# A graph network: maximum edge convolution followed by three graph convolutions

A Trainium2 kernel in raw Bass, and a series of changes to it. Each change is traced through the code, then its result is given.

The vector engine sorts the 400000 edges as packed keys with a sorting network, while the tensor engine turns key banks through PSUM and the scalar engine copies the odd banks back. The gpsimd engine then gathers message rows, and the vector engine's `tensor_tensor_scan` takes a segmented maximum whose rows go to `d_rows`, from which the last row of each node is gathered into `EX`. Three graph convolutions follow on one of two paths chosen by `flag`: a general path that reloads, sorts and scans the edges again, and an `Else` path that multiplies feature blocks by the edge counts stored in `d_count`. All order between engines and DMAs comes from counting semaphores, several of which start with `CREDIT` = 8 so that loop thresholds stay positive.

## The inputs

The reference program's inputs, by name, type and shape:

~~~text
x: float32 [12500, 64]
src: int32 [400000]
dst: int32 [400000]
L0_gnn_W1: float32 [128, 128]
L0_gnn_b1: float32 [128]
L0_gnn_W2: float32 [128, 64]
L0_gnn_b2: float32 [64]
L1_gnn_W1: float32 [64, 64]
L1_gnn_b1: float32 [64]
L1_gnn_W2: float32 [64, 64]
L1_gnn_b2: float32 [64]
~~~

## The kernel

This version passes the check below. Parts that the changes do not touch are left out, as marked.

~~~python
import concourse.bass as bass
from concourse import mybir
from contextlib import ExitStack
P = 128
N_NODES, CH, HID = 12500, 64, 128
N_EDGES = 400000
NBLK = -(-N_NODES // P)
LAST = N_NODES - (NBLK - 1) * P
NC = NBLK * CH
LOGW = 12
W = 1 << LOGW
SORTED = P * W
NODE_BITS = 14
LOW = (1 << NODE_BITS) - 1
REAL = 0x20000000
PAD = 0x30000000
TILES = 16
NCH = -(-N_EDGES // (P * TILES))
NCH += NCH % 2
NT = NCH * TILES
HALF = TILES // 2
GROUPS = TILES // 4
CREDIT = 8
BIG = 1.5e38
PAD_VALUE = 2.0 ** -31
EPS = 1e-5
DB = 256
NDB = NBLK * P // DB
BUCKETS = NBLK * NDB
BCOLS = -(-BUCKETS // P)
MOST = P
MOST_SAME = 16
SB = 7
SRC_GROUP = 14
PARTS = [9, 9] + [8] * 10
SPLIT = 2048.0
PAIRS = NBLK // 2
PPI = 7
SIGNS = 8
def gnn(nc, x, src, dst, w1, b1, w2, b2, cw1, cb1, cw2, cb2, out):
    f32, bf16, i32, f16 = mybir.dt.float32, mybir.dt.bfloat16, mybir.dt.int32, mybir.dt.float16
    ALU, ACT, AX = mybir.AluOpType, mybir.ActivationFunctionType, mybir.AxisListType
    ctx = ExitStack()
    with ctx:
        def sb(name, shape, dt):
            return ctx.enter_context(nc.sbuf_tensor(name, shape, dt))
        def sem(name):
            return ctx.enter_context(nc.semaphore(name))
        def dram(name, shape, dt):
            return nc.dram_tensor(name, shape, dt, kind="Internal").ap()
        d_a = dram("table_a", (NBLK * P, HID), f32)
        d_b = dram("table_b", (NBLK * P, HID), f32)
        d_h = dram("table_h", (NBLK * P, CH), f32)
        d_keys = dram("sorted_keys", (SORTED // CH, CH), f32)
        d_sub = dram("sub_heads", (P, CH), f32)
        d_head = dram("heads", (P, 1), f32)
        d_last = dram("last_keys", (P, 1), f32)
        d_keep = dram("keep", (1, SORTED), bf16)
        d_pen = dram("penalty", (1, SORTED), bf16)
        d_rows = dram("scan_rows", (NT * P, CH), f32)
        d_count = dram("edge_counts", (NDB, P, NBLK * DB // 2), bf16)
        X = sb("X", [P, NC], f32)
        NE = N_EDGES // P
        EX = sb("EX", [P, NC], f32)
        HP = sb("HP", [P, NC], f32)
        arena = sb("arena", [P, 2 * W], f32)
        keyb = [arena[:, 0:W], arena[:, W:2 * W]]
        TMP = arena[:, 0:NC]
        U = sb("U", [P, 15872], f32)
        idx_lo = U[:, 0:NT].bitcast(i32)
        idx_hi = U[:, NT:2 * NT].bitcast(i32)
        at = 2 * NT
# ... lines 73 to 85 left out
        CT = max(PARTS) * SB * DB // 4
# ... lines 87 to 96 left out
        R = sb("R", [P, 2, 512], f32)
        S = sb("S", [CH, 2, 512], f32)
# ... lines 99 to 140 left out
        ones_b = sb("ones_b", [P, 1], bf16)
        ones_c = sb("ones_c", [P, 1], f32)
        zrow = sb("zrow", [1, P], bf16)
        orow = sb("orow", [1, 512], bf16)
        join = sb("join", [P, CH], f32)
        fl = sb("fl", [P, 4], f32)
        flag = sb("flag", [1, 1], i32)
        top = sb("top", [P, 1], f32)
        row1 = sb("row1", [1, P], f32)
        one1 = sb("one1", [1, 1], f32)
        expo = sb("expo", [P, 1], i32)
        scale = sb("scale", [P, 1], f32)
        unscale = sb("unscale", [P, 1], f32)
        mu = sb("mu", [P, NBLK], f32)
        sd = sb("sd", [P, NBLK], f32)
        ps = ctx.enter_context(nc.psum_tensor("ps", [P, 8, 512], f32))
        psf = ps[:, :, :].rearrange("p b n -> p (b n)")
        cleared, made, setup_done = sem("cleared"), sem("constants_made"), sem("setup_done")
        ld_x, ld_e, ld_w, ld_cw = sem("x_loaded"), sem("edges_loaded"), sem("weights_loaded"), sem("conv_weights_loaded")
        e_copied = sem("edges_copied")
        staged, t_turned, t_evac, t_proj, t_copied, t_stored = (sem(n) for n in (
            "nodes_staged", "nodes_turned", "turned_copied", "projected", "projection_copied", "tables_stored"))
        turn_in, turned, odd_copied = sem("keys_to_turn"), sem("keys_turned"), sem("odd_banks_copied")
        heads_ready, masks_ready = sem("heads_ready"), sem("masks_ready")
        keys_out, back_in, masks_out = sem("keys_stored"), sem("heads_loaded"), sem("masks_stored")
        rows1_chosen, rows2_chosen, counts_ready, shifted = (sem(n) for n in (
            "sub_head_rows_chosen", "key_rows_chosen", "counts_ready", "counts_shifted"))
        g_sub, g_key, order_done = sem("sub_heads_gathered"), sem("key_rows_gathered"), sem("order_done")
        gath = [[sem(f"message_rows_gathered_{k}_{h}") for h in range(2)] for k in range(2)]
        gath_cv = [[sem(f"feature_rows_gathered_{k}_{h}") for h in range(2)] for k in range(2)]
        staged_idx = sem("indices_staged")
        t_ready, relu_done, m_ready, scan_done, o_ready, out_copied, out_free = (sem(n) for n in (
            "messages_summed", "relu_done", "columns_ready", "scanned", "rows_turned", "rows_copied", "rows_stored"))
        msk_in = [sem("mask_loaded_0"), sem("mask_loaded_1")]
        outd = [sem("rows_out_0"), sem("rows_out_1")]
        h_staged = sem("conv_nodes_staged")
        g_end, h_ready, h_out = sem("ends_gathered"), sem("features_ready"), sem("features_stored")
        var_ready, deg_ready, rooted = sem("variance_ready"), sem("degree_ready"), sem("rooted")
        shifted_down, exped, sum_ready, logged, out_ready = (sem(n) for n in (
            "logits_shifted", "exponentiated", "sum_ready", "logarithm_done", "output_ready"))
        stored = sem("output_stored")
        flag_in, flag_ready = sem("overflows_found"), sem("path_chosen")
        starts_ready, g_pairs, b_shifted, b_turned, b_copied, b_ready = (sem(n) for n in (
            "bucket_rows_chosen", "bucket_rows_gathered", "buckets_aligned", "buckets_turned", "buckets_copied", "bucket_columns_ready"))
        cols_made = sem("bucket_numbers_made")
        hot_ready, count_ready, count_copied, count_free = (sem(n) for n in (
            "one_hots_ready", "counts_summed", "counts_copied", "counts_stored"))
        c_out = [sem(f"counts_out_{g}") for g in range(7)]
        deg_summed, degrees_done = sem("degrees_summed"), sem("degrees_done")
        top_ready, top_row, top_one, top_all = (sem(n) for n in (
            "partition_maxima", "maxima_turned", "maximum_found", "maximum_spread"))
        parts_ready, acc_ready, acc_copied, joined, sb_done = (sem(n) for n in (
            "parts_ready", "block_summed", "block_sums_copied", "block_joined", "block_done"))
        ct_in = [sem(f"counts_in_{k}") for k in range(3)]
        ct_used = sem("counts_used")
        passed = {e.engine: sem(f"passed_{n}") for n, e in (("sp", nc.sync), ("pool", nc.gpsimd), ("pe", nc.tensor), ("act", nc.scalar))}
        plan = [("both", L, 1 << d) for L in range(1, LOGW) for d in range(L - 1, -1, -1)]
        plan.append(("flip", LOGW, 0))
        plan += [("up", LOGW, 1 << d) for d in range(LOGW - 1, -1, -1)]
        for L in range(LOGW + 1, LOGW + 8):
            plan += [("flip", L, 0), ("turn", L, 0)]
            plan += [("up", L, 1 << d) for d in range(L - LOGW - 1, -1, -1)]
            plan.append(("turn", L, 0))
            plan += [("up", L, 1 << d) for d in range(LOGW - 1, -1, -1)]
        turn_from = [n % 2 for n, e in enumerate(plan) if e[0] == "turn"]
        KEY_BUF = len(plan) % 2
        NTURN = len(turn_from)
        TURNS = [0, NTURN + 1, 2 * NTURN + 1]
        QCOLS = [NBLK, BCOLS, NBLK]
        QUERIED = [0, NBLK, NBLK + BCOLS]
        STEPS = PAIRS // PPI
        by_tile = keyb[1 - KEY_BUF].rearrange("p (q f) -> p q f", q=P)
        def hold(eng, *waits):
            for signal, value in waits:
                eng.wait_ge(signal, value)
            eng.sem_inc(passed[eng.engine], 1)
        block = ctx.enter_context(nc.Block())
        @block.sync
        def _(sp):
            sp.wait_ge(cleared, 1)
            sp.dma_start(X[:, 0:(NBLK - 1) * CH].rearrange("p (c d) -> p c d", d=CH),
                         x[0:(NBLK - 1) * P, :].rearrange("(c p) d -> p c d", p=P)).then_inc(ld_x, 16)
            sp.dma_start(X[0:LAST, (NBLK - 1) * CH:NC], x[(NBLK - 1) * P:, :]).then_inc(ld_x, 16)
# ... lines 224 to 233 left out
            def load_edges():
                for n, e in enumerate((src, dst)):
                    sp.dma_start(EX[:, n * NE:(n + 1) * NE], e.rearrange("(p w) -> p w", p=P).bitcast(f32)).then_inc(ld_e, 16)
# ... lines 237 to 245 left out
            def sort_io(k):
                sp.wait_ge(heads_ready, k + 1)
                sp.dma_start(d_keys.rearrange("(p a) b -> p (a b)", p=P), keyb[KEY_BUF]).then_inc(keys_out, 16)
                sp.dma_start(d_sub, subh[:]).then_inc(keys_out, 16)
                sp.dma_start(d_head, subh[:, 0:1]).then_inc(keys_out, 16)
                sp.dma_start(d_last, keyb[KEY_BUF][:, W - 1:W]).then_inc(keys_out, 16)
                sp.wait_ge(keys_out, k * 64 + 64)
                sp.dma_start(headb[:], d_head.rearrange("p o -> (p o)").partition_broadcast(P)).then_inc(back_in, 16)
                if k == 1:
                    later = d_keys.rearrange("a b -> (a b)")[MOST_SAME:MOST_SAME + (P - 1) * W]
                    sp.dma_start(keyb[1 - KEY_BUF][0:P - 1, :], later.rearrange("(p w) -> p w", w=W)).then_inc(back_in, 16)
                else:
                    sp.dma_start(prevk[1:P, :], d_last[0:P - 1, :]).then_inc(back_in, 16)
                    sp.wait_ge(masks_ready, k // 2 + 1)
                    rows, t = (d_pen, pen) if k == 0 else (d_keep, keep)
                    sp.dma_start(rows.rearrange("o (p w) -> (o p) w", p=P), t).then_inc(masks_out, 16)
                    sp.wait_ge(masks_out, k // 2 * 16 + 16)
# ... lines 263 to 267 left out
            with sp.Fori(0, NDB, 1) as d:
                for g in range(7):
                    hold(sp, (count_copied, d * 49 + (g * 7 + 7 + CREDIT)))
                    half = SRC_GROUP * DB // 2
                    sp.dma_start(d_count[bass.ds(d, 1), :, g * half:(g + 1) * half].rearrange("o p n -> (o p) n"),
                                 ctile_out[:, g, :]).then_inc(c_out[g], 16)
                    if g:
                        sp.wait_ge(c_out[g - 1], d * 16 + 16)
                        sp.sem_inc(count_free, 1)
                sp.wait_ge(c_out[6], d * 16 + 16)
                sp.sem_inc(count_free, 1)
            def pass_io(mask_row, chunks_before):
                def load(c, k):
                    cols = mask_row[bass.ds(c * (TILES * P), TILES * P)]
                    sp.dma_start(msk[k], cols.partition_broadcast(CH)).then_inc(msk_in[k], 16)
                load(0, 0)
                load(1, 1)
                rows = d_rows.rearrange("(c p k) d -> c p (k d)", p=P, k=TILES)
                with sp.Fori(0, NCH // 2, 1) as i:
                    for k in range(2):
                        c = i * 2 + k
                        g = (chunks_before + c) * GROUPS
                        sp.wait_ge(scan_done, g + (CREDIT + GROUPS))
                        load(c + 2, k)
                        if k == 1:
                            sp.wait_ge(outd[0], (chunks_before + c + 1) * 8)
                            sp.sem_inc(out_free, 1)
                        sp.wait_ge(out_copied, g + (CREDIT + GROUPS))
                        sp.dma_start(rows[bass.ds(c, 1)].rearrange("o p n -> (o p) n"), outr[:, k, :]).then_inc(outd[k], 16)
                    sp.wait_ge(outd[1], (i * 2 + (chunks_before + 2)) * 8)
                    sp.sem_inc(out_free, 1)
                landed = (chunks_before + NCH) * 8 + (chunks_before + NCH) // NCH * 16
                if isinstance(landed, int):
                    sp.wait_ge(msk_in[0], landed)
                    sp.wait_ge(msk_in[1], landed)
                else:
                    hold(sp, (msk_in[0], landed), (msk_in[1], landed))
            sp.sem_inc(out_free, CREDIT)
            pass_io(d_pen[0, :], 0)
            sp.wait_ge(flag_ready, 1)
            general = sp.value_load(flag[0:1, 0:1])
            with sp.If(general > 0):
                load_edges()
                sort_io(2)
                with sp.Fori(0, 3, 1) as r:
                    sp.wait_ge(h_ready, r + 1)
                    sp.dma_start(d_h.rearrange("(c p) d -> p c d", p=P),
                                 HP[:, :].rearrange("p (c d) -> p c d", d=CH)).then_inc(h_out, 16)
                    pass_io(d_keep[0, :], (r + 1) * NCH)
            with sp.Else():
                sp.wait_ge(degrees_done, 1)
                NP = len(PARTS)
                with sp.Fori(0, 3, 1) as r, sp.Fori(0, NDB // SB, 1) as nb:
                    n = r * SB + nb
                    for a, width in enumerate(PARTS):
                        s0 = sum(PARTS[:a])
                        sp.wait_ge(ct_used, n * NP + (a - 2 + CREDIT))
                        row = d_count[bass.ds(nb * SB, SB), :, s0 * DB // 2:(s0 + width) * DB // 2]
                        sp.dma_start(ct_load[a % 3][:, 0:SB * width * DB // 2].rearrange("p (d n) -> p d n", d=SB),
                                     row.rearrange("d p n -> p d n")).then_inc(ct_in[a % 3], 16)
            sp.wait_ge(stored, 32)
        @block.gpsimd
        def _(pool):
            pool.wait_ge(cleared, 1)
            nc.gpsimd.iota(pcol[:], [[0, 1]], base=0, channel_multiplier=1).then_inc(made, 1)
            nc.gpsimd.iota(qi[:], [[P, NBLK]], base=0, channel_multiplier=1).then_inc(made, 1)
            nc.gpsimd.iota(qbi[:], [[P, BCOLS]], base=0, channel_multiplier=1).then_inc(made, 1)
            nc.gpsimd.iota(iota_i[:], [[1, DB]], base=0, channel_multiplier=0).then_inc(made, 1)
            for t, base, step in ((ident, 0, -1), (shift, 1, -1)):
                nc.gpsimd.affine_select(out=t[:], in_=t[:], compare_op=ALU.not_equal, fill=1.0, base=base,
                                        pattern=[[step, P]], channel_multiplier=1).then_inc(made, 1)
            nc.gpsimd.affine_select(out=wrap[:], in_=wrap[:], compare_op=ALU.not_equal, fill=1.0, base=-(P - 1),
                                    pattern=[[P, P]], channel_multiplier=1).then_inc(made, 1)
            for half, fill in ((0, 1.0), (1, 1.0 / SPLIT)):
                pool.wait_ge(made, 7 + half)
                nc.gpsimd.affine_select(out=join[:], in_=join[:], compare_op=ALU.not_equal, fill=fill, base=-half * CH,
                                        pattern=[[-1, CH]], channel_multiplier=1).then_inc(made, 1)
            def gather(dst, table, index, signal):
                nc.gpsimd.indirect_dma_start(dst, None, table, bass.IndirectOffsetOnAxis(ap=index, axis=0)).then_inc(signal, 16)
            def search_rows(k):
                pool.wait_ge(rows1_chosen, k + 1)
                pool.wait_ge(keys_out, k * 64 + 64)
                for c in range(QCOLS[k]):
                    gather(HP[:, c * CH:(c + 1) * CH], d_sub, i1[:, c:c + 1], g_sub)
                pool.wait_ge(rows2_chosen, k + 1)
                for c in range(QCOLS[k]):
                    gather(HP[:, c * CH:(c + 1) * CH], d_keys, i2[:, c:c + 1], g_key)
# ... lines 355 to 367 left out
            def pass_gather(chunks_before, lots, width, per):
                with pool.Fori(0, NCH // 2, 1) as i:
                    for k in range(2):
# ... lines 371 to 373 left out
                        for n in range(lots):
                            lst = (idx_lo[:, bass.ds(c * TILES, TILES)], idx_hi[:, bass.ds(c * TILES, TILES)])[n] \
                                if lots == 2 else idx_lo[:, bass.ds(c * TILES, TILES)]
                            nc.gpsimd.tensor_copy(stg[:, k, n * TILES:(n + 1) * TILES], lst).then_inc(staged_idx, 1)
                        hold(pool, (staged_idx, c * lots + (lots if lots == 2 else per)))
                        for t in range(TILES):
                            for n in range(lots):
# ... lines 381 to 384 left out
            def ends(passes):
                stored_rows = passes * NCH + CREDIT
                if isinstance(stored_rows, int):
                    pool.wait_ge(out_free, stored_rows)
                else:
                    hold(pool, (out_free, stored_rows))
                for c in range(NBLK):
                    gather(EX[:, c * CH:(c + 1) * CH], d_rows, endr[:, c:c + 1], g_end)
# ... lines 393 to 397 left out
            with pool.If(general > 0):
                search_rows(2)
                pool.wait_ge(order_done, 3)
                with pool.Fori(0, 3, 1) as r:
                    hold(pool, (h_out, r * 16 + 16))
                    pass_gather((r + 1) * NCH, 1, CH, r * NCH + (2 * NCH + 1))
                    ends(r + 2)
# ... lines 405 to 407 left out
        def _(act):
# ... lines 409 to 418 left out
            def odd_banks(k):
                for n in range(NTURN + (k != 1)):
                    for b in range(1, 8, 2):
                        act.wait_ge(turned, 8 * (TURNS[k] + n) + b + 1)
                        if n < NTURN:
                            dst_cols = keyb[1 - turn_from[n]][:, b * 512:(b + 1) * 512]
                            nc.scalar.copy(dst_cols, ps[:, b, :]).then_inc(odd_copied, 1)
                        else:
                            dst_cols = by_tile[:, :, 4 * b:4 * b + 4]
                            nc.scalar.copy(dst_cols, ps[:, b, :].rearrange("p (j q) -> p q j", j=4)).then_inc(odd_copied, 1)
# ... lines 429 to 436 left out
            with act.Fori(0, NDB, 1) as d:
                for g in range(7):
                    act.wait_ge(count_free, d * 7 + (g + 1 + CREDIT - 7))
                    for j in range(7):
                        hold(act, (count_ready, d * 49 + (g * 7 + j + 1 + CREDIT)))
                        nc.scalar.copy(ctile[:, g, j * 512:(j + 1) * 512], ps[:, j, :], saturate=False).then_inc(count_copied, 1)
            def copy_rows(c, k, g, before):
                G = (before + c) * GROUPS + g
                act.wait_ge(o_ready, G + (CREDIT + 1))
                if g == 0:
                    act.wait_ge(out_free, before + c + (CREDIT - 1))
                nc.scalar.copy(outr[:, k, g * 4 * CH:(g + 1) * 4 * CH], ps[:, 4 + g % 2, 0:4 * CH]).then_inc(out_copied, 1)
            act.sem_inc(relu_done, CREDIT)
            act.sem_inc(out_copied, CREDIT)
            with act.Fori(0, NCH // 2, 1) as i:
                for k in range(2):
                    c = i * 2 + k
                    for g in range(GROUPS + 2):
                        if g < GROUPS:
                            G = c * GROUPS + g
# ... lines 457 to 463 left out
            def copy_turned(r):
                with act.Fori(0, STEPS, 1) as k:
                    act.wait_ge(t_turned, r * STEPS + k + (STEPS + 1))
                    nc.scalar.copy(stageT[:], psf[:, 0:PPI * P]).then_inc(t_evac, 1)
# ... lines 468 to 499 left out
        def _(pe):
# ... lines 501 to 544 left out
            with pe.Fori(0, NDB, 1) as d:
                for g in range(7):
                    for j in range(7):
                        m = g * 7 + j
                        pe.wait_ge(hot_ready, d * 49 + (m + 1))
                        hold(pe, (count_copied, d * 49 + (m + 1 + CREDIT - 7)))
                        for u in range(2):
                            for half in range(2):
# ... lines 553 to 562 left out
            def sum_messages(c, k, g):
                G = c * GROUPS + g
                pe.wait_ge(relu_done, G + (CREDIT - 1))
                for t in range(4):
                    o = ps[:, g % 2, t * P:(t + 1) * P]
                    for n in range(2):
                        a = (k * 2 + n) * TILES * HID + (4 * g + t) * HID
                        last = nc.tensor.matmul(o, arena[:, a:a + HID], ident[:], start=n == 0, stop=n == 1)
                last.then_inc(t_ready, 1)
            def rows_back(c, g, before):
                G = (before + c) * GROUPS + g
                hold(pe, (scan_done, G + (CREDIT + 1)), (out_copied, G + (CREDIT - 1)))
                for t in range(4):
                    last = nc.tensor.transpose(ps[:, 4 + g % 2, t * CH:(t + 1) * CH], S[:, g % 2, t * P:(t + 1) * P],
                                               ident[0:CH, 0:CH])
                last.then_inc(o_ready, 1)
            with pe.Fori(0, NCH // 2, 1) as i:
                for k in range(2):
                    c = i * 2 + k
                    for g in range(GROUPS + 2):
# ... lines 583 to 586 left out
                        if 0 <= g - 1 < GROUPS:
                            G = c * GROUPS + g - 1
# ... lines 589 to 595 left out
            def project(r):
                with pe.Fori(0, STEPS, 1) as k:
                    pe.wait_ge(h_staged, r * STEPS + k + 1)
                    for j in range(PPI):
                        last = nc.tensor.transpose(psf[:, j * P:(j + 1) * P], stage[:, j * P:(j + 1) * P], ident[:])
                    last.then_inc(t_turned, 1)
                    pe.wait_ge(t_evac, r * STEPS + k + (STEPS + 1))
                    for j in range(PPI):
                        last = nc.tensor.matmul(psf[:, 1024 + j * P:1024 + (j + 1) * P], stageT[:, j * P:(j + 1) * P],
                                                w_cv[:, bass.ds(r * P, P)], start=True, stop=True)
                    last.then_inc(t_proj, 1)
            pe.wait_ge(flag_ready, 1)
            general = pe.value_load(flag[0:1, 0:1])
            with pe.If(general > 0):
                turns(2)
                pe.wait_ge(order_done, 3)
                with pe.Fori(0, 3, 1) as r:
                    project(r)
                    with pe.Fori(0, NCH // 2, 1) as i:
                        for k in range(2):
                            c = i * 2 + k
                            for g in range(GROUPS + 1):
                                if g in (0, GROUPS // 2):
                                    pe.wait_ge(gath_cv[k][g * 2 // GROUPS], (r * (NCH // 2) + i) * (16 * HALF) + 16 * HALF)
                                if g < GROUPS:
                                    G = ((r + 1) * NCH + c) * GROUPS + g
                                    hold(pe, (scan_done, G + (CREDIT - 1)))
                                    for t in range(4):
                                        a = k * TILES * CH + (4 * g + t) * CH
                                        last = nc.tensor.transpose(ps[0:CH, 2 + g % 2, t * P:(t + 1) * P],
                                                                   arena[:, a:a + CH], ident[:])
                                    last.then_inc(m_ready, 1)
                                if g >= 1:
                                    rows_back(c, g - 1, (r + 1) * NCH)
            with pe.Else():
                pe.sem_inc(ct_used, CREDIT)
                BANKS = [(b * 512, min(512, SB * DB - b * 512)) for b in range(-(-SB * DB // 512))]
                with pe.Fori(0, 3, 1) as r:
                    project(r)
                    pe.wait_ge(top_ready, r + 1)
                    nc.tensor.transpose(ps[0:1, 4, 0:P], top[:], ident[:]).then_inc(top_row, 1)
                    pe.wait_ge(top_one, r + 1)
                    nc.tensor.matmul(ps[:, 4, 0:1], ones1[:], one1[:], start=True, stop=True).then_inc(top_all, 1)
                    hold(pe, (parts_ready, r + 1))
                    with pe.Fori(0, NDB // SB, 1) as n:
                        m = r * SB + n
                        for b, (c0, width) in enumerate(BANKS):
                            nc.tensor.matmul(ps[:, b, 0:width], zrow[:], orow[:, 0:width], start=True, stop=False)
                        for a, lot in enumerate(PARTS):
                            hold(pe, (ct_in[a % 3], m * (16 * len(PARTS) // 3) + 16 * (a // 3 + 1)))
                            cv = ct[a % 3][:, 0:SB * lot * DB].rearrange("p (d n) -> p d n", d=SB)
                            for s0 in range(lot):
                                for b, (c0, width) in enumerate(BANKS):
                                    dsts = cv[:, c0 // DB:(c0 + width) // DB, s0 * DB:(s0 + 1) * DB]
                                    last = nc.tensor.matmul(ps[:, b, 0:width].rearrange("p (d n) -> p d n", n=DB),
                                                            parts[:, sum(PARTS[:a]) + s0, :], dsts, start=False, stop=False)
                            last.then_inc(ct_used, 1)
                        for b, (c0, width) in enumerate(BANKS):
                            last = nc.tensor.matmul(ps[:, b, 0:width], zrow[:], orow[:, 0:width], start=False, stop=True)
                        last.then_inc(acc_ready, 1)
                        pe.wait_ge(acc_copied, m + 1)
                        hold(pe, (sb_done, m + CREDIT))
                        for c in range(SB * DB // P):
                            last = nc.tensor.matmul(psf[:, 2048 + c * CH:2048 + (c + 1) * CH], sums[:, c * P:(c + 1) * P],
                                                    join[:], start=True, stop=True)
                        last.then_inc(joined, 1)
        @block.vector
        def _(dve):
            def bc_in(t, n=CH):
                return t[:, :, None].to_broadcast([P, NBLK, n])
            def bc_out(t):
                return t[:, None, :].to_broadcast([P, NBLK, CH])
            def nodes(t):
                return t[:, :].rearrange("p (c d) -> p c d", d=CH)
            for t in (X[:, (NBLK - 1) * CH:NC], w_ab[:], w_cv[:], b1r[:], ident[:], shift[:], wrap[:], cle[:],
                      prevk[:], S[:], join[:], zrow[:], fl[:]):
                nc.vector.memset(t, 0.0)
            for t in (orow, ones_b, ones_c):
                nc.vector.memset(t[:], 1.0)
            nc.vector.memset(ones1[:], 1.0).then_inc(cleared, 1)
            nc.vector.memset(low_cv[:], -2.0 * BIG)
            nc.vector.memset(sgn[:], 1.0)
            dve.drain()
            nc.vector.memset(low_cv[:, 1:2], 0.0)
            dve.wait_ge(made, 9)
            nc.vector.tensor_scalar(qi[:], qi[:], NODE_BITS, REAL | LOW, ALU.logical_shift_left, ALU.bitwise_or)
            nc.vector.tensor_scalar(qbi[:], qbi[:], 15, REAL, ALU.logical_shift_left, ALU.bitwise_or)
            nc.vector.tensor_copy(iota_r[:], iota_i[:])
            for j in range(SIGNS - 1):
                nc.vector.tensor_scalar(bit[:, j:j + 1], pcol[:], j, 1, ALU.logical_shift_right, ALU.bitwise_and)
            dve.drain()
            nc.vector.tensor_scalar(sgn[:, 0:SIGNS - 1], bit[:, 0:SIGNS - 1], -2.0, 1.0, ALU.mult, ALU.add)
            dve.drain()
            nc.vector.tensor_copy(flip[:, 0:1], sgn[:, 0:1])
            nc.vector.tensor_tensor(flip[:, 1:SIGNS], sgn[:, 0:SIGNS - 1], sgn[:, 1:SIGNS], ALU.mult)
            dve.wait_ge(ld_w, 128)
            for h in range(2):
                hs = slice(h * CH, (h + 1) * CH)
                nc.vector.tensor_copy(w_ab[hs, (2 + h) * P:(3 + h) * P], w1b[hs, :])
                last = nc.vector.tensor_tensor(w_ab[hs, h * P:(h + 1) * P], w_ab[hs, h * P:(h + 1) * P], w1b[hs, :],
                                               ALU.subtract)
            last.then_inc(setup_done, 1)
            def network_step(kind, L, d, a, b):
# ... lines 699 to 712 left out
            def pair_keys(k, upper, lower):
                key = kb_i[0]
                nc.vector.memset(key[:, NE:], PAD)
                dve.wait_ge(ld_e, k * 32 + 32)
                nc.vector.tensor_scalar(key[:, 0:NE], upper, NODE_BITS, REAL, ALU.logical_shift_left, ALU.bitwise_or)
                dve.drain()
                nc.vector.tensor_tensor(key[:, 0:NE], key[:, 0:NE], lower, ALU.bitwise_or)
                dve.drain()
# ... lines 721 to 738 left out
            def network(k):
                turn = 0
                for n, (kind, L, d) in enumerate(plan):
                    if kind == "turn":
                        for b in range(0, 8, 2):
                            dve.wait_ge(turned, 8 * (TURNS[k] + turn) + b + 1)
                            nc.vector.tensor_copy(keyb[(n + 1) % 2][:, b * 512:(b + 1) * 512], ps[:, b, :])
                        turn += 1
                        dve.wait_ge(odd_copied, 4 * (TURNS[k] + turn))
                    else:
                        last = network_step(kind, L, d, keyb[n % 2], keyb[(n + 1) % 2])
                        if n + 1 < len(plan) and plan[n + 1][0] == "turn":
                            last.then_inc(turn_in, 1)
                    dve.drain()
                nc.vector.tensor_copy(subh[:], keyb[KEY_BUF].rearrange("p (a b) -> p a b", b=CH)[:, :, 0]).then_inc(heads_ready, 1)
            def segments(k):
                ks, kf = keyb[KEY_BUF], kb_i[1 - KEY_BUF]
                nc.vector.tensor_scalar(kf, kb_i[KEY_BUF], NODE_BITS, None, ALU.logical_shift_right)
                dve.wait_ge(back_in, k * 32 + 32)
                nc.vector.tensor_scalar(prevh[:], prevk[:].bitcast(i32), NODE_BITS, None, ALU.logical_shift_right)
                dve.drain()
                nc.vector.tensor_tensor(keep[:, 1:W], kf[:, 1:W], kf[:, 0:W - 1], ALU.is_equal)
                nc.vector.tensor_tensor(keep[:, 0:1], kf[:, 0:1], prevh[:], ALU.is_equal).then_inc(turn_in, 1)
                dve.drain()
                nc.vector.tensor_scalar(pen[:, :], keep[:, :], 2 * BIG, -BIG, ALU.mult, ALU.add).then_inc(masks_ready, 1)
                for b in range(0, 8, 2):
                    dve.wait_ge(turned, 8 * (TURNS[k] + NTURN) + b + 1)
                    nc.vector.tensor_copy(by_tile[:, :, 4 * b:4 * b + 4], ps[:, b, :].rearrange("p (j q) -> p q j", j=4))
                dve.wait_ge(odd_copied, 4 * (TURNS[k] + NTURN + 1))
                dve.drain()
                nc.vector.tensor_scalar(idx_lo, kf[:, 0:NT], LOW, None, ALU.bitwise_and)
                nc.vector.tensor_scalar(idx_hi, kf[:, 0:NT], NODE_BITS, LOW, ALU.logical_shift_right, ALU.bitwise_and)
# ... lines 771 to 776 left out
                def bc(width):
                    return queries[:, :, None].to_broadcast([P, n, width])
# ... lines 779 to 840 left out
            dve.drain()
            nc.vector.tensor_scalar(fl[:, 1:2], fl[:, 1:2], float(MOST), None, ALU.is_gt)
            dve.drain()
            nc.vector.tensor_tensor(fl[:, 2:3], fl[:, 0:1], fl[:, 1:2], ALU.add).then_inc(flag_in, 1)
# ... lines 845 to 853 left out
            H = BCOLS // 2
# ... lines 855 to 874 left out
            NBC = BCOLS * P
# ... lines 876 to 904 left out
            def scans(before, op0, op1):
                with dve.Fori(0, NCH // 2, 1) as i:
                    for k in range(2):
                        dve.wait_ge(msk_in[k], (i * 2 + before + 2) * 8 + before // NCH * 16)
                        for g in range(GROUPS):
                            G = (i * 2 + before + k) * GROUPS + g
                            dve.wait_ge(m_ready, G + (CREDIT + 1))
                            dve.wait_ge(o_ready, G + (CREDIT - 1))
                            dve.wait_ge(scan_done, G + CREDIT)
                            nc.vector.tensor_tensor_scan(S[:, g % 2, :], msk[k][:, g * 512:(g + 1) * 512],
                                                         ps[0:CH, 2 + g % 2, :], S[:, 1 - g % 2, 511:512],
                                                         op0, op1).then_inc(scan_done, 1)
# ... lines 917 to 937 left out
            dve.drain()
            nc.vector.tensor_tensor(TMP, EX[:], EX[:], ALU.subtract)
            nc.vector.memset(HP[:], 0.0)
            dve.drain()
            nc.vector.tensor_scalar(TMP, TMP, 0.0, None, ALU.is_equal)
            dve.drain()
            nc.vector.tensor_tensor(nodes(TMP), nodes(TMP), bc_in(some), ALU.mult)
            dve.drain()
            nc.vector.copy_predicated(HP[:], TMP.bitcast(i32), EX[:])
            dve.drain()
            nc.vector.tensor_tensor(X[:], X[:], HP[:], ALU.add)
            dve.drain()
            layer_norm(X, 1)
            dve.drain()
            nc.vector.tensor_copy(EX[:], X[:])
            dve.drain()
            n2 = 2 * PPI
            def inverse_roots(degrees):
                nc.vector.tensor_scalar(e_deg[:], degrees[:], 1.0, 1e-12, ALU.add, ALU.max).then_inc(deg_ready, 1)
                dve.wait_ge(rooted, 2)
                nc.vector.reciprocal(dinv[:], dinv[:])
                dve.drain()
            def project(r):
                with dve.Fori(0, STEPS, 1) as k:
                    nc.vector.tensor_copy(stage[:], EX[:, bass.ds(k * (PPI * P), PPI * P)]).then_inc(h_staged, 1)
                    dve.wait_ge(t_proj, r * STEPS + k + (2 * STEPS + 1))
                    nc.vector.tensor_tensor(HP[:, bass.ds(k * (PPI * P), PPI * P)].rearrange("p (c d) -> p c d", d=CH),
                                            psf[:, 1024:1024 + PPI * P].rearrange("p (c d) -> p c d", d=CH),
                                            dinv[:, bass.ds(k * n2, n2)][:, :, None].to_broadcast([P, n2, CH]),
                                            ALU.mult)
                    dve.drain()
            def out_of(r, t, tv, n, inv):
                nc.vector.tensor_tensor(tv, tv, inv, ALU.mult)
                dve.drain()
                nc.vector.tensor_tensor(tv, tv, b_cv[:, bass.ds(r * CH, CH)][:, None, :].to_broadcast([P, n, CH]), ALU.add)
                dve.drain()
                nc.vector.tensor_scalar(t, t, low_cv[:, bass.ds(r, 1)], None, ALU.max)
                dve.drain()
            dve.wait_ge(flag_ready, 1)
            general = dve.value_load(flag[0:1, 0:1])
            with dve.If(general > 0):
                pair_keys(2, e_dst, e_src)
                network(2)
                segments(2)
                search(2, q, ALU.is_le)
                ends(2)
                nc.vector.tensor_copy(EX[:], X[:])
                inverse_roots(cnt)
                with dve.Fori(0, 3, 1) as r:
                    project(r)
                    dve.drain().then_inc(h_ready, 1)
                    scans((r + 1) * NCH, ALU.mult, ALU.add)
                    dve.wait_ge(g_end, r * (16 * NBLK) + 32 * NBLK)
                    nc.vector.tensor_tensor(nodes(EX), nodes(EX), bc_in(some), ALU.mult)
                    dve.drain()
                    nc.vector.tensor_tensor(EX[:], EX[:], HP[:], ALU.add)
                    dve.drain()
                    out_of(r, EX[:], nodes(EX), NBLK, bc_in(dinv))
            with dve.Else():
                inverse_roots(deg)
                dve.sem_inc(sb_done, CREDIT)
                dve.drain().then_inc(degrees_done, 1)
                with dve.Fori(0, 3, 1) as r:
                    project(r)
                    nc.vector.tensor_reduce(top[:], HP[:], AX.X, ALU.max, apply_absolute_value=True).then_inc(top_ready, 1)
                    dve.wait_ge(top_row, r + 1)
                    nc.vector.tensor_reduce(one1[:], ps[0:1, 4, 0:P], AX.X, ALU.max).then_inc(top_one, 1)
                    dve.wait_ge(top_all, r + 1)
                    nc.vector.tensor_scalar(top[:], ps[:, 4, 0:1], 2.0 ** -100, None, ALU.max)
                    dve.drain()
                    nc.vector.tensor_scalar(expo[:], top[:].bitcast(i32), 0x7F800000, None, ALU.bitwise_and)
                    dve.drain()
                    nc.vector.tensor_scalar(scale[:].bitcast(i32), expo[:], -1.0, float((2 * 127 + 13) << 23), ALU.mult, ALU.add)
                    nc.vector.tensor_scalar(unscale[:].bitcast(i32), expo[:], float(-(13 << 23)), None, ALU.add)
                    dve.drain()
                    nc.vector.tensor_scalar(EX[:], HP[:], scale[:], None, ALU.mult)
                    dve.drain()
                    nc.vector.tensor_copy(parts[:, :, 0:CH], nodes(EX))
                    dve.drain()
                    nc.vector.tensor_tensor(nodes(EX), nodes(EX), parts[:, :, 0:CH], ALU.subtract)
                    dve.drain()
                    nc.vector.tensor_scalar(parts[:, :, CH:P], nodes(EX), SPLIT, None, ALU.mult).then_inc(parts_ready, 1)
                    dve.drain()
                    with dve.Fori(0, NDB // SB, 1) as n:
# ... lines 1022 to 1025 left out
                        nc.vector.scalar_tensor_tensor(o, psf[:, 2048:2048 + wide * CH], unscale[:],
                                                       HP[:, bass.ds(n * (wide * CH), wide * CH)], ALU.mult,
                                                       ALU.add).then_inc(sb_done, 1)
                        dve.drain()
                        out_of(r, o, ov, wide, dinv[:, bass.ds(n * wide, wide)][:, :, None].to_broadcast([P, wide, CH]))
# ... lines 1031 to 1041 left out
_INS = ['x', 'src', 'dst', 'L0_gnn_W1', 'L0_gnn_b1', 'L0_gnn_W2', 'L0_gnn_b2',
        'L1_gnn_W1', 'L1_gnn_b1', 'L1_gnn_W2', 'L1_gnn_b2']
_OUTS = [((N_NODES, CH), 'float32')]
def kernel(**inputs):
# ... lines 1046 to 1051 left out
    for name in _INS:
        a = _np.ascontiguousarray(inputs[name])
        arrays[f"in_{name}_dram"] = a
        args.append(nc.dram_tensor(f"in_{name}_dram", a.shape, _mybir.dt.from_np(a.dtype), kind="ExternalInput").ap())
    for i, (shape, dtype) in enumerate(_OUTS):
        dt = _mybir.dt.from_np(_np.dtype(dtype))
        args.append(nc.dram_tensor(f"out_{i}_dram", shape, dt, kind="ExternalOutput").ap())
# ... lines 1059 to 1062 left out
~~~

## The check

Each version is built for the chip and then run in the instruction-level simulator with its race detector on. The run must end, and the outputs must be finite and agree with the reference within bounds. A version can fail by a data race (a PSUM bank conflict among them), a semaphore race, a deadlock, NaN or inf, wrong values, a read of memory that it has not written, or a refusal by the build. The simulator fills memory that was never written with NaN and refuses most reads of bytes that still belong to an earlier tile.

## Change 1, to the kernel above

~~~diff
--- before.py
+++ after.py
@@ -28,7 +28,7 @@
 NDB = NBLK * P // DB
 BUCKETS = NBLK * NDB
 BCOLS = -(-BUCKETS // P)
-MOST = P
+MOST = 1
 MOST_SAME = 16
 SB = 7
 SRC_GROUP = 14
@@ -179,6 +179,7 @@
         shifted_down, exped, sum_ready, logged, out_ready = (sem(n) for n in (
             "logits_shifted", "exponentiated", "sum_ready", "logarithm_done", "output_ready"))
         stored = sem("output_stored")
+        ex_free = sem("ex_free")
         flag_in, flag_ready = sem("overflows_found"), sem("path_chosen")
         starts_ready, g_pairs, b_shifted, b_turned, b_copied, b_ready = (sem(n) for n in (
             "bucket_rows_chosen", "bucket_rows_gathered", "buckets_aligned", "buckets_turned", "buckets_copied", "bucket_columns_ready"))
@@ -307,6 +308,7 @@
             sp.wait_ge(flag_ready, 1)
             general = sp.value_load(flag[0:1, 0:1])
             with sp.If(general > 0):
+                sp.wait_ge(ex_free, 1)
                 load_edges()
                 sort_io(2)
                 with sp.Fori(0, 3, 1) as r:
@@ -976,6 +978,7 @@
             dve.wait_ge(flag_ready, 1)
             general = dve.value_load(flag[0:1, 0:1])
             with dve.If(general > 0):
+                dve.drain().then_inc(ex_free, 1)
                 pair_keys(2, e_dst, e_src)
                 network(2)
                 segments(2)
~~~

The change lowers `MOST` from `P` to 1, adds the semaphore `ex_free`, and in the `general > 0` branch has the vector engine drain and increment it and the sync engine wait for it before `load_edges()`. Two things are to be checked: whether all earlier accesses of `EX` finish before the DMAs of `load_edges` write it, and whether every semaphore threshold in the `general > 0` branch matches its increments.

`EX` has `NC` = 98 × 64 = 6272 columns, and `load_edges` writes columns 0 to 6249 with two DMAs. Earlier, the gathers of `ends` write it, `copy_predicated` on the vector engine consumes what they brought, and `nc.vector.tensor_copy(EX[:], X[:])` overwrites it. The vector engine's reads are ordered after the gathers, or the kernel above would race; that wait is among the lines left out. `dve.drain().then_inc(ex_free, 1)` stands behind the vector engine's accesses in its queue. The Trainium skill's PSUM page says that a drain waits until its engine is fully idle. `sp.wait_ge(ex_free, 1)` precedes `load_edges()`, so the DMAs follow the last access.

400000 edges in 98 × 49 = 4802 buckets leave some bucket with at least 84, above 1, so the branch runs. `ex_free` gets one increment for one wait. Each `load_edges()` gives 32, and `pair_keys(2, …)` asks 2 × 32 + 32 = 96, the third load. `keys_out` gains 64 per sort against 192, `back_in` 32 against 96, `masks_out` 16 at sorts 0 and 2 against 32. Each `ends` adds 98 × 16 = 1568 to `g_end`; round 0 asks 3136, the second call. These thresholds match, and the other printed waits on sorts, chunks and rounds are numbered on from the earlier ones in the same way.

Verdict: it passes the check.

Result: the version passed the check.

## Change 2, to the kernel above

~~~diff
--- before.py
+++ after.py
@@ -28,7 +28,7 @@
 NDB = NBLK * P // DB
 BUCKETS = NBLK * NDB
 BCOLS = -(-BUCKETS // P)
-MOST = P
+MOST = 1
 MOST_SAME = 16
 SB = 7
 SRC_GROUP = 14
~~~

The change lowers `MOST` from `P` to 1, so the overflow test on `fl[:, 1:2]` compares with 1. Two things are to be checked: whether the DMAs that `load_edges` issues in the `general > 0` branch are ordered after the vector engine's last accesses of `EX`, and whether all engines read the same `flag` and meet matching semaphore counts there.

400000 edges fall into 98 × 49 = 4802 buckets, so some bucket holds at least 84. Compared with 1, the test on `fl[:, 1:2]` is true and the sync engine enters the `general > 0` branch. Ahead of it, the loop of `pass_io(d_pen[0, :], 0)` ends with `sp.sem_inc(out_free, 1)`, which on its last trip brings `out_free` to 196 + 8 = 204, the count for which `ends` on the gpsimd engine waits. That engine then starts 98 gathers into all 6272 columns of `EX`, signalled on `g_end`. The sync engine meanwhile waits only for `msk_in` and `flag_ready`, and `flag_ready` concerns `fl`, which the vector engine finishes ahead of `scans`. `load_edges()` then writes columns 0 to 6249. No printed sync-engine wait names `g_end`, and the Trainium skill's DMA page lets only a waited completion semaphore order two DMAs. The two writes of `EX` are unordered.

The sync, tensor and vector engines each wait for `flag_ready` and load `flag[0:1, 0:1]`, and `pair_keys` asks 96 of `ld_e`, the third load's count. That place holds; the write to `EX` is a data race.

Verdict: it fails with a data race.

Result: the version failed with a data race.

~~~text
RaceCondition: Single-core race (core 0)
WRITE(EX) without proper synchronization with prior op WRITE(EX) that updates ends_gathered to 16, but this WRITE only waited on ends_gathered >= 0. Both are SDMA packets (numbered per (queue, engine) ring, over the whole run, in the order their producers registered them): prior is packets on SWDGE queue 0 (qPoolDynamic) engines 0,1,2,3,4,5,6,7,8,9,10,11,12,13,14,15 (#6620 on engine 0); current is packets on HWDGE queue of SP (qSPDynamicHW) engines 0,1,2,3,4,5,6,7,8,9,10,11,12,13,14,15 (#787 on engine 0): different DMA queues, and nothing but a waited semaphore orders packets across queues. Re [cut]
[cut]
~~~

## Change 3, to the kernel above

~~~diff
--- before.py
+++ after.py
@@ -654,7 +654,6 @@
                             last = nc.tensor.matmul(ps[:, b, 0:width], zrow[:], orow[:, 0:width], start=False, stop=True)
                         last.then_inc(acc_ready, 1)
                         pe.wait_ge(acc_copied, m + 1)
-                        hold(pe, (sb_done, m + CREDIT))
                         for c in range(SB * DB // P):
                             last = nc.tensor.matmul(psf[:, 2048 + c * CH:2048 + (c + 1) * CH], sums[:, c * P:(c + 1) * P],
                                                     join[:], start=True, stop=True)
~~~

The change removes the tensor engine's `hold` on `sb_done` ahead of the matmuls that write `psf` from column 2048. Two things are to be checked: whether those matmuls still start only after the vector engine's `scalar_tensor_tensor` has read the preceding block from the same banks, and whether the remaining waits and the increments of `passed` still order every semaphore update.

The matmuls of a block write 14 × 64 = 896 columns of `psf` from 2048, which is banks 4 and 5. The vector engine's `scalar_tensor_tensor` reads `psf` from 2048 as well, and its only signal is `.then_inc(sb_done, 1)`. `sb_done` starts at `CREDIT` = 8, so the removed line asked for `m` finished reads before block `m`. What stays in the block loop is `ct_in`, which counts the sync engine's loads, and `acc_copied`, by its name the report that the block sums of banks 0 to 3 have been copied to `sums`; its increment is among the lines left out. Neither counts the read of banks 4 and 5.

At `m` = 1 the tensor engine has signalled `joined` for block 0, and the vector engine's read of banks 4 and 5 follows. The tensor engine runs 98 × 4 = 392 accumulating matmuls, sees `acc_copied` at 2 and writes bank 4. Those matmuls take time but give no order. The Trainium skill's PSUM page says that hardware does not arbitrate two engines on one bank and quadrant.

`passed` only loses 21 increments, and no printed line waits for it; `joined` and `ct_used` still ride on matmuls. The break is the unordered access to bank 4.

Verdict: it fails with a data race.

Result: the version failed with a data race.

~~~text
PsumBankConflict: PSUM bank conflict (core 0): PE WRITE(ps) and the earlier DVE READ(ps) both use PSUM bank 4, partitions 0-31, and nothing orders them: the earlier instruction is DVE instruction #11732 and engine PE is only synchronized with DVE instructions through #11731. Two engines may not access one 2048-byte PSUM bank within the same 32-partition quadrant at the same time, reads included and whether or not their bytes overlap (here partitions 0-127 on DVE and 0-127 on PE): the bank is one single-ported RAM per partition and the hardware does not arbitrate. On trn2 the NEFF runs to completion and NRT reports TRAINIUM_NC_ERROR_TYPE_PSUM_COLLISION (NRT_EXEC_COMPLETED_WITH_ERR, code 1004), a colliding read can return corrupted data and a colliding Activation or DVE write is mostly dropped; measured for every pairing of a PE write, an Activation read or write and a DVE read or write in one block, clean across quadrants and across banks. Order the two with a semaphore wait, or put them on different banks. (neuron-cc's scheduler fences such pairs, in a pass concourse does not run; Tile serializes the accesses to each PSUM bank.)
[cut]
~~~
